# A change to a kernel

A Trainium2 kernel in raw Bass. Each change is traced through the code before it is run; then its result is given, and at the end why.

## The inputs

From the reference program:

~~~python
kernel_name = 'mk_adj_resnorm_d2_adj_r2_fa58e3'
~~~

The reference program's inputs, by name, type and shape:

~~~text
x: float32 [128, 128, 128]
adj: float32 [128, 128]
L0_gnn_Wg0: float32 [128, 128]
L0_gnn_bg0: float32 [128]
L0_gnn_Wg1: float32 [128, 128]
L0_gnn_bg1: float32 [128]
L0_gnn_Wih: float32 [4, 512, 128]
L0_gnn_Whh: float32 [4, 512, 128]
L0_gnn_bih: float32 [4, 512]
L0_gnn_bhh: float32 [4, 512]
L1_gnn_W1: float32 [256, 128]
L1_gnn_b1: float32 [256]
L1_gnn_g1: float32 [256]
L1_gnn_be1: float32 [256]
L1_gnn_W2: float32 [128, 256]
L1_gnn_b2: float32 [128]
L1_gnn_g2: float32 [128]
L1_gnn_be2: float32 [128]
~~~

## The kernel

This version passes the check below. Parts that the changes do not touch are left out, as marked.

~~~python
import math
from contextlib import ExitStack
import numpy as np
import concourse.bass as bass
from concourse import mybir
F32 = mybir.dt.float32
F16 = mybir.dt.float16
F32R = mybir.dt.float32r
ALU = mybir.AluOpType
ACT = mybir.ActivationFunctionType
P = 128
BANK = 512
EPS = 1e-5
GB = 8
SKIPS = (2, 3, 4)
W_SCALE = 2.0 ** 6
A_SCALE = 2.0 ** 4
H_SCALE = 2.0 ** 14
GATES_FIRST = ("i", "g", "o")
GATES_NEXT = ("i", "g", "f", "o")
GATE_AT = {"i": 0, "f": 1, "g": 2, "o": 3}
LSTM_JOBS = [("lstm", 1, c) for c in range(2)] + [("lstm", p, k) for p in SKIPS for k in range(p)]
def gates_of(job):
    return GATES_FIRST if job[1] == 1 or job[2] == 0 else GATES_NEXT
def columns_of(job):
    return BANK if job[1] == 1 else GB * (P // job[1])
def matmul_us(columns, passes):
    return passes * (columns / 2.4 + 2.5) / 1e3
ROUNDED_US = 0.235
MIX_US = 2 * matmul_us(2 * P + 7, 1)
WIDE_US = 2 * matmul_us(2 * BANK, 1)
def vector_us(columns, rate=1):
    return (77 + columns / rate) / 960 - 0.01
def scalar_us(columns, pointers):
    return (51 + 93 * pointers + columns / 1.2) / 1e3
FRONT_PAIRED = 3
BACK_WIDE = 2
LAST_APART = True
def front_stage(paired=False):
    ops, bank_free = [], None
    for stage, parts, before in (("mix0", 4, None), ("lin0", 1, "mix0"), ("lin1", 4, "lin0"), ("mix1", 4, "lin1")):
# ... lines 42 to 57 left out
BANK_OF = {"i": 0, "g": 1, "f": 2, "o": 0}
def bank_of(job, gate):
    return 2 if gate == "o" and gates_of(job) == GATES_FIRST else BANK_OF[gate]
def bank_reader(job, gate):
    return [n for n in gates_of(job) if bank_of(job, n) == BANK_OF[gate]][-1]
# ... lines 63 to 121 left out
        after = ("back", "mixed_low", min(n, 1)) if wide else ("back", "z_stats", n - 1) if n else ("back", "mixed_low", 1)
# ... lines 123 to 141 left out
def count_signals():
    total, at = {}, {}
    for _, op, _, _ in front_stage() + lstm_stage() + back_stage():
        name = signal_of(op)
        if name:
            total[name] = total.get(name, 0) + 1
            at[op] = total[name]
    return total, at
EARLIER = {
# ... lines 151 to 160 left out
SIGNAL_US = {"PE": {"ACT": 0.21, "DVE": 0.2, "PE": 4.0}, "ACT": {"PE": 0.29, "DVE": 0.16},
             "DVE": {"PE": 0.18, "DVE": 0.13, "ACT": 0.13, "POOL": 0.16}, "POOL": {"DVE": 0.2}}
AHEAD = {("DVE", "odd"): 0.1, ("DVE", "even"): 0.1, ("DVE", "front"): 0.3, ("DVE", "back"): -0.15,
         ("ACT", "back"): 0.4}
AHEAD_KIND = {("ACT", "mix0", "out"): 0.75, ("ACT", "lin0", "out"): -0.05, ("ACT", "lstm", 3): 0.05,
              ("ACT", "back", "z_stored"): -0.15, ("DVE", "back", "residual"): 0.1, ("DVE", "back", "stats"): 0.05}
AHEAD_LAST = {("back", 3): 0.15, ("front", 1): 0.1, ("back", 1): -0.2, ("front", 0): -0.05, ("odd", 0): -0.05}
AHEAD_OP = {
# ... lines 169 to 280 left out
def ahead(engine, stream, op, from_last):
    kind = op[0][0:2] if isinstance(op[0], tuple) else op[0:2]
    return (AHEAD_OP.get((engine, stream, op), 0) + AHEAD.get((engine, stream), 0) + AHEAD_KIND.get((engine, *kind), 0)
            + AHEAD_LAST.get((stream, from_last), 0))
# ... lines 285 to 293 left out
    at = dict.fromkeys(queue, 0)
# ... lines 295 to 319 left out
def cut_order(halves):
    order = plan_order(halves)
    cuts = [t for t, q, op in order["PE"] if op == ("mix0", "product", 0, 0) and q % 2 == 0]
    chunks = {e: [[(q - 2 * k, op) for t, q, op in ops
                   if (k == 0 or t >= cuts[k]) and (k + 1 == len(cuts) or t < cuts[k + 1])]
                  for k in range(len(cuts))] for e, ops in order.items()}
    runs = [(k0, k1) for k0 in range(1, len(cuts)) for k1 in range(k0 + 1, len(cuts))
            if all(c[k] == c[k0] for c in chunks.values() for k in range(k0, k1))
            and all(q + 2 * k0 >= by for c in chunks.values() for q, op in c[k0] for by, _ in EARLIER.get(op, ()))]
    return chunks, max(runs, key=lambda r: r[1] - r[0])
def gnn_lstm_kernel(nc, x, adj, adjT, w0, b0_rep, w1, b1_rep, wih1, b_ih, b_hh, wr, gw1, gw2, vec1, vec2, out):
    HALVES = x.shape[0]
    GROUPS = HALVES // 2
    HW = GB * P
    CHUNKS = HALVES * 2
    PER, AT = count_signals()
    CHUNK_OF, (LOOP_FROM, LOOP_TO) = cut_order(HALVES)
    x1_dram = nc.dram_tensor("x1_kept", [HALVES, P, HW], F32, kind="Internal").ap()
    with ExitStack() as ctx:
        def sb(name, shape, dt=F32):
            return ctx.enter_context(nc.sbuf_tensor(name, shape, dt))
        def sem(name):
            return ctx.enter_context(nc.semaphore(name))
# ... lines 343 to 362 left out
        small = sb("small", [P, 16])
        neg_half = sb("neg_half", [P, GB])
        z = sb("z", [P, CHUNKS, 2, BANK])
        z_moments = sb("z_moments", [P, 2, CHUNKS, 6])
        x_front = sb("x_front", [P, 2, BANK])
        mixed = sb("mixed", [P, 2, BANK])
        h0T_at = nc.sbuf_base
        h0T = sb("h0T", [P, 2, BANK])
        h1_lo = nc.alloc_sbuf_tensor_at("h1_lo", [P, 2, BANK], F32R, offset=h0T_at)
        h1_hi = sb("h1_hi", [P, 2, BANK], F32R)
        def two(name, shape, dt=F32):
            return [sb(f"{name}{h}", shape, dt) for h in range(2)]
        h_hi = two("h_hi", [P, P, GB], F16)
        h_lo = two("h_lo", [P, P, GB], F16)
        s_hi = two("s_hi", [P, BANK], F16)
        s_lo = two("s_lo", [P, BANK], F16)
        acts = {n: two(f"gate_{n}", [P, BANK]) for n in "igfo"}
        cell = two("cell", [P, BANK])
        rows_sb = sb("rows_sb", [P, 2, BANK])
        normed_sb = sb("normed_sb", [P, 2, BANK])
        rows = rows_sb
        normed = normed_sb
        scale_diag, shift_diag, ones = (h0T[:, 0, n * P:(n + 1) * P] for n in range(3))
        shapes = (("bn", (GB, 6)), ("comb", (3, GB)), ("veps", (GB,)), ("rstd", (GB,)), ("mean_rstd", (GB,)))
        terms = {name: [sb(name, [P, *shape])[:]] for name, shape in shapes}
        for u in range(1, 4):
            at = 96 * (u - 1)
            for name, shape in shapes:
                size = math.prod(shape)
                t = acts["i"][0][:, at:at + size]
                terms[name].append(t.rearrange("p (a n) -> p a n", a=shape[0]) if len(shape) > 1 else t)
                at += size
        bn, comb, veps, rstd, mean_rstd = (terms[name] for name, _ in shapes)
        mv = sb("mv", [P, 2, 2])
        w_stage = z[:, 0:len(SKIPS), :, :]
        gw1_stage = z[:, len(SKIPS), 0, 0:2 * P].rearrange("p (j n) -> p j n", j=2)
        wih1_stage = z[:, len(SKIPS), 1, 0:3 * P].rearrange("p (j n) -> p j n", j=3)
        gate_bank = [[ctx.enter_context(nc.psum_tensor(f"gate_bank{h}{n}", [P, BANK], F32)) for n in range(3)]
                     for h in range(2)]
        front_bank = ctx.enter_context(nc.psum_tensor("front_bank", [P, BANK], F32))
        back_bank = ctx.enter_context(nc.psum_tensor("back_bank", [P, BANK], F32))
        setup_bank = gate_bank[1][2]
        row_bank = [gate_bank[0][0:2], gate_bank[1][0:2], [gate_bank[0][2], gate_bank[1][2]],
                    [front_bank, back_bank]]
        sem_adjT = sem("adjT_loaded")
# ... lines 408 to 425 left out
        S = {name: [sem(f"{name}{h}") for h in range(2)] if name in lstm_signals else sem(name) for name in PER}
# ... lines 427 to 436 left out
        last_z_stored = sem("last_z_stored")
        early_moments = sem("early_z_moments")
        sem_bn1 = sem("bn1_step")
        sem_bn1_pow = sem("bn1_pow")
        bn1_mean = sem("bn1_mean")
        r_ready = sem("r_ready")
        r_split = sem("r_split")
        r_high = sem("r_high")
        w2_ready = sem("w2_ready")
        z2_full = [sem(f"z2_full{m}") for m in range(4)]
        z2_kept = [sem(f"z2_kept{m}") for m in range(4)]
        z2_early = sem("early_z2_moments")
        sem_bn2 = sem("bn2_step")
        sem_bn2_pow = sem("bn2_pow")
        z2_terms = sem("z2_terms_ready")
        x1_back = sem("x1_back")
        x1_back_end = sem("x1_back_end")
        bn2_mean = sem("bn2_mean")
        y_full = [sem(f"y_full{u}") for u in range(4)]
        y_mom = [sem(f"y_moments{u}") for u in range(4)]
        y_rstd = [sem(f"y_rstd{u}") for u in range(4)]
        y_norm = [sem(f"y_normed{u}") for u in range(4)]
        y_last = sem("y_last_normed")
        y_here = sem("y_normed_by_vector")
        y_out = sem("y_stored")
        y_shift = [sem(f"y_shift{u}") for u in range(4)]
        def signal(ins, op, h):
            name = signal_of(op)
            ins.then_inc(S[name][h] if name in lstm_signals else S[name], 1)
        def wait(eng, op, g, h):
            name = signal_of(op)
            if name in lstm_signals:
                eng.wait_ge(S[name][h], g * PER[name] + AT[op])
            else:
                eng.wait_ge(S[name], g * (2 * PER[name]) + (h * PER[name] + AT[op]))
        def wait_earlier(eng, op, g, h, by):
            h_then = (h - by) % 2
            g_then = g + (h - by) // 2 if (h - by) // 2 else g
            if not (isinstance(g_then, int) and g_then < 0):
                wait(eng, op, g_then, h_then)
        def loads(g, h, extra=0):
            return g * 32 + (16 * h + 16 + extra)
        def run(eng, engine, emit):
            def chunk(k, at):
                for q, op in CHUNK_OF[engine][at]:
                    emit(op, k + q // 2 if q // 2 else k, q % 2)
            for k in range(LOOP_FROM):
                chunk(k, k)
            with eng.Fori(LOOP_FROM, LOOP_TO) as k:
                chunk(k, LOOP_FROM)
            for k in range(LOOP_TO, len(CHUNK_OF[engine])):
                chunk(k, k)
        def paired(g, h):
            return isinstance(g, int) and 2 * g + h < FRONT_PAIRED
        def wide(g, h):
            return isinstance(g, int) and 2 * g + h >= HALVES - BACK_WIDE
        def agg(n):
            both = rows[:, n, :].bitcast(F16)
            return both[:, 0:BANK], both[:, BANK:2 * BANK]
        def front_to(g, h, n):
            return back_bank if paired(g, h) and n == 1 else front_bank
        def back_to(g, h, n):
            return gate_bank[0][n - 1] if wide(g, h) and n else back_bank
# ... lines 500 to 502 left out
        TURN = 8
        FIRST_SPLIT, SPLIT = (7,), (2, 6, 7)
        FIRST_RELUS, RELU_ORDER = (0, 1, 2, 3, 4, 7, 5, 6), (2, 0, 1, 6, 3, 4, 7, 5)
        def split_parts(c, k, j):
            return 2 * k + j + 1 if isinstance(c, int) and c == 0 else (
                c * (2 * len(SPLIT)) + (2 * k + j + 1 - 2 * (len(SPLIT) - len(FIRST_SPLIT))))
        def turn_order(c):
            return (FIRST_SPLIT, FIRST_RELUS) if isinstance(c, int) and c == 0 else (SPLIT, RELU_ORDER)
# ... lines 511 to 514 left out
        LAST = HALVES // 4 - 1
        free_at_start = [z2_kept, y_norm]
        FIRST_LOADS, LOADS = 4, 8
        STAY_WARM = 20
        WARM_UP = 8
        block = ctx.enter_context(nc.Block())
        def flat(t):
            return t.rearrange("p a n -> p (a n)")
        def last_z_bank(n):
            return last_bank[(0, 2, 1, 3)[n]]
        def half_of(dram, g, h):
            if isinstance(g, int):
                return dram[2 * g + h]
            return dram[bass.ds(2 * g + h, 1)].rearrange("o p n -> p (o n)")
        def x1_at(g, h):
            return z[:, bass.ds(4 * g + 2 * h, 2), 1, :]
        @block.sync
        def _(sp):
            sp.dma_start(x_front[:, 0, :], x[0][:, 0:BANK]).then_inc(sem_x_first, 16)
            sp.dma_start(x_front[:, 1, :], x[0][:, BANK:2 * BANK]).then_inc(sem_x, 16)
            for dst, src in ((adj_sb[:], adj), (w0_sb[:], w0), (bias0[:], b0_rep),
                             (w1_sb[:], w1)):
                sp.dma_start(dst, src).then_inc(sem_first, 16)
            for dst, src in ((bias1[:], b1_rep), (lstm_bias[:], b_ih), (bhh_sb[:], b_hh), (wih1_stage, wih1),
                             (gw1_stage, gw1), (gw2_sb[:], gw2), (v1_sb[:], vec1), (v2_sb[:], vec2)):
                sp.dma_start(dst, src).then_inc(sem_loaded, 16)
            sp.dma_start(w_stage, wr).then_inc(sem_wr, 16)
            sp.dma_start(flat(rows[:]), x[0]).then_inc(sem_xb, 16)
            def next_front(g, h):
                wait(sp, ("mix0", "product", 1, 3), g, h)
                g_next, h_next = (g, 1) if h == 0 else (g + 1, 0)
                sp.dma_start(flat(x_front[:]), half_of(x, g_next, h_next)).then_inc(sem_x, 16)
            def back(g, h, more=True):
                wait(sp, ("back", "normed", 1), g, h)
                sp.dma_start(half_of(x1_dram, g, h), flat(normed[:])).then_inc(sem_kept, 16)
                if more:
                    wait(sp, ("back", "z", 3), g, h)
                    g_next, h_next = (g, 1) if h == 0 else (g + 1, 0)
                    sp.dma_start(flat(rows[:]), half_of(x, g_next, h_next)).then_inc(sem_xb, 16)
            for q in range(4):
                next_front(q // 2, q % 2)
# ... lines 556 to 562 left out
            back(GROUPS - 3, 1)
            for q in range(HALVES - 4, HALVES - 1):
                back(q // 2, q % 2, q + 2 < HALVES)
            sp.wait_ge(last_normed, 2)
            sp.dma_start(x1_dram[HALVES - 1], flat(normed[:])).then_inc(sem_kept, 16)
            sp.wait_ge(sem_kept, 16 * HALVES)
            def fetch_x1(g, h, signal):
                for c in range(2):
                    sp.wait_ge(z2_full[2 * h + c], g + 1)
                sp.dma_start(x1_at(g, h), half_of(x1_dram, g, h).rearrange("p (a n) -> p a n", a=2)
                             ).then_inc(signal, 16)
            with sp.Fori(0, GROUPS - 1) as g:
                for h in range(2):
                    fetch_x1(g, h, x1_back)
            for h in range(2):
                fetch_x1(GROUPS - 1, h, x1_back_end)
            def store(t, u):
                g, h = 2 * t + u // 2, u % 2
                sp.wait_ge(y_norm[u], t + 2)
                sp.dma_start(half_of(out, g, h).rearrange("p (a n) -> p a n", a=2), x1_at(g, h)).then_inc(y_out, 16)
            with sp.Fori(0, LAST) as t:
                for u in range(4):
                    store(t, u)
            for u in range(2):
                store(LAST, u)
            sp.wait_ge(y_here, 1)
            store(LAST, 2)
            for n in range(2):
                if n == 0:
                    sp.wait_ge(y_last, 1)
                else:
                    sp.wait_ge(y_here, 2)
                sp.dma_start(out[HALVES - 1][:, n * BANK:(n + 1) * BANK], z[:, CHUNKS - 2 + n, 1, :]
                             ).then_inc(y_out, 16)
            sp.wait_ge(y_out, 16 * (HALVES + 1))
        @block.gpsimd
        def _(pool):
            for pair in free_at_start:
                for s in pair:
                    pool.sem_inc(s, 1)
            nc.gpsimd.memset(ident[:], 0.0).then_inc(sem_ident, 1)
            nc.gpsimd.memset(neg_half[:], -0.5).then_inc(sem_ident, 1)
            pool.wait_ge(sem_ident, 2)
            nc.gpsimd.affine_select(out=ident[:], in_=ident[:], compare_op=ALU.not_equal, fill=1.0, base=0,
                                    pattern=[[-1, P]], channel_multiplier=1).then_inc(sem_ident, 1)
            pool.wait_ge(sem_degree, 4)
            nc.gpsimd.tensor_tensor(small[:, 3:4], small[:, 2:3], neg_half[:, 0:1], ALU.pow).then_inc(sem_setup_pool, 1)
            def emit(op, g, h):
                wait(pool, ("back", "moments", 2), g, h)
                signal(nc.gpsimd.tensor_tensor(rstd[0][:], veps[0][:], neg_half[:], ALU.pow), op, h)
            run(pool, "POOL", emit)
            for n in range(2):
                at = slice(4 * n, 4 * n + 4)
                pool.wait_ge(last_moments, 4 * n + 4)
                nc.gpsimd.tensor_tensor(rstd[0][:, at], veps[0][:, at], neg_half[:, at], ALU.pow).then_inc(last_rstd, 1)
            pool.wait_ge(sem_bn1, 2)
            nc.gpsimd.tensor_tensor(small[:, 6:8], small[:, 4:6], neg_half[:, 0:2], ALU.pow).then_inc(sem_bn1_pow, 1)
            for c in range(CHUNKS // TURN):
                split, relus = turn_order(c)
                for k, m in enumerate(split):
                    parts = r_parts[SPLIT.index(m)]
                    pool.wait_ge(r_ready, c * (2 * TURN) + (2 * relus.index(m) + 2))
                    if c > 1 or (c and m in FIRST_SPLIT):
                        pool.wait_ge(z2_full[m % 4], (c - 1) * (TURN // 4) + (m // 4 + 1))
                    for j in range(2):
                        nc.gpsimd.tensor_copy(parts[:, j, 0:BANK], z[:, c * TURN + m, j, :]).then_inc(r_high, 1)
                    for j in range(2):
                        pool.wait_ge(r_high, split_parts(c, k, j))
                        nc.gpsimd.tensor_tensor(parts[:, j, BANK:2 * BANK], z[:, c * TURN + m, j, :],
                                                parts[:, j, 0:BANK], ALU.subtract).then_inc(r_split, 1)
            pool.wait_ge(sem_bn2, 2)
            nc.gpsimd.tensor_tensor(small[:, 13:14], small[:, 12:13], neg_half[:, 0:1], ALU.pow).then_inc(sem_bn2_pow, 1)
            def row_powers(t, u, at=slice(0, GB), seen=0):
                first_twice = 1 if u == 0 and not seen and not (isinstance(t, int) and t == 0) else 0
                done = t + 1 + first_twice + seen
                pool.wait_ge(y_mom[u], 4 * done)
                nc.gpsimd.tensor_tensor(rstd[u][:, at], veps[u][:, at], neg_half[:, at], ALU.pow).then_inc(y_rstd[u], 1)
                pool.wait_ge(y_rstd[u], done)
                nc.gpsimd.tensor_tensor(mean_rstd[u][:, at], comb[u][:, 2, at], rstd[u][:, at], ALU.mult
                                        ).then_inc(y_shift[u], 1)
            row_powers(0, 0, slice(0, 4))
            row_powers(0, 0, slice(4, 8), 1)
            for u in range(1, 4):
                row_powers(0, u)
            for t in range(1, LAST + 1):
                for u in range(4):
                    row_powers(t, u)
        def window(t, p, k):
            nw = P // p
            return t[:, k:k + p * (nw - 1) + 1:p, :]
        def by_node(t):
            return t.rearrange("p (w b) -> p w b", b=GB)
        @block.tensor
        def _(pe):
            mm = nc.tensor.matmul
            def keep_warm(bank, count):
                for _ in range(count):
                    mm(bank[:], s_hi[0][:, 0:P], s_hi[0][:], start=True, stop=True)
# ... lines 661 to 778 left out
                def high_part(dst, w, v, start):
                    mm(dst, w[0], v[0], start=start, stop=False)
                    mm(dst, w[1], v[0], start=False, stop=False)
# ... lines 782 to 830 left out
            def z2_turn(c):
                split, relus = turn_order(c)
                for m in range(TURN):
                    to = z2_bank[m % 4][:]
                    pe.wait_ge(z2_kept[m % 4], c * (TURN // 4) + (m // 4 + 1))
                    if m in split:
                        parts = r_parts[SPLIT.index(m)]
                        pe.wait_ge(r_split, split_parts(c, split.index(m), 1))
                        for j in range(2):
                            high, low = parts[:, j, 0:BANK], parts[:, j, BANK:2 * BANK]
                            mm(to, w2_hi[:, j, :], high, start=(j == 0), stop=False)
                            mm(to, w2_lo[:, j, :], high, start=False, stop=False)
                            last = mm(to, w2_hi[:, j, :], low, start=False, stop=(j == 1))
                    else:
                        for j in range(2):
                            pe.wait_ge(r_ready, c * (2 * TURN) + (2 * relus.index(m) + j + 1))
                            last = mm(to, gw2_sb[:, j, :],
                                      z[:, bass.ds(c * TURN + m, 1), j, :].rearrange("p o n -> p (o n)"),
                                      start=(j == 0), stop=(j == 1))
                    last.then_inc(z2_full[m % 4], 1)
            z2_turn(0)
            with pe.Fori(1, CHUNKS // TURN) as c:
                z2_turn(c)
            def x1_rows(t, u, n, first):
                return mm(row_bank[u][n][:], ident[:],
                          z[:, bass.ds(8 * t + (2 * u + n), 1), 1, :].rearrange("p o n -> p (o n)"),
                          start=first, stop=not first, skip_group_check=True)
            def shift_in(to, stop=False):
                for b in range(4):
                    last = mm(to[:, b * P:(b + 1) * P], ones, shift_diag, start=False, stop=stop and b == 3,
                              skip_group_check=True)
                return last
            def z2_rows(t, u, n, b, stop):
                at = slice(b * P, (b + 1) * P)
                return mm(row_bank[u][n][:, at],
                          z[:, 8 * t + 2 * u + n, 0, at], scale_diag,
                          start=False, stop=stop, skip_group_check=True)
            def rows_out(t, u, x1_there=()):
                pe.wait_ge(y_norm[u], t + 1)
                for n in range(2):
                    if n not in x1_there:
                        x1_rows(t, u, n, True)
                    shift_in(row_bank[u][n])
                    for b in range(4):
                        last = z2_rows(t, u, n, b, b == 3)
                    last.then_inc(y_full[u], 1)
            pe.wait_ge(x1_back, 16 * (HALVES - 2))
            for u in range(2):
                pe.wait_ge(z2_kept[u], CHUNKS // 4 + 1)
            for u, n in ((0, 0), (0, 1), (1, 0)):
                x1_rows(0, u, n, True)
            for m in range(2, 4):
                pe.wait_ge(z2_kept[m], CHUNKS // 4 + 1)
            pe.wait_ge(z2_terms, 2)
            for b in range(4):
                z2_rows(0, 0, 0, b, False)
            pe.wait_ge(z2_terms, 3)
            for n in range(2):
                if n:
                    for b in range(4):
                        z2_rows(0, 0, n, b, False)
                shift_in(row_bank[0][n], True).then_inc(y_full[0], 1)
            rows_out(0, 1, (0,))
            for u in range(2, 4):
                rows_out(0, u)
            pe.wait_ge(x1_back_end, 32)
            for t in range(1, HALVES // 4):
                for u in range(4):
                    rows_out(t, u)
        @block.scalar
        def _(act):
            activation = nc.scalar.activation
            act.dma_start(adjT_sb[:], adjT).then_inc(sem_adjT, 16)
            act.wait_ge(sem_zeros, 1)
            activation(small[:, 0:1], s_hi[0][:, 0:1], ACT.Sigmoid)
            def weights_high(s):
                activation(w_hi[:, s], w_stage[:, s], ACT.Copy, scale=W_SCALE).then_inc(sem_high, 1)
            def first_weights():
                act.wait_ge(sem_wr, 16)
                weights_high(0)
            def other_weights():
                weights_high(1)
                weights_high(2)
                activation(gw1_hi[:], gw1_stage, ACT.Copy, scale=W_SCALE).then_inc(sem_high, 1)
            first_pair = {(0, ("mix1", "out", 1)): first_weights, (1, ("lin0", "out", 1)): other_weights}
            def emit(op, g, h):
                emit_one(op, g, h)
                if isinstance(g, int) and g == 0 and (h, op) in first_pair:
                    first_pair[h, op]()
            def emit_one(op, g, h):
                if isinstance(op[0], tuple):
                    job, what = op[0:2]
                    n = columns_of(job)
# ... lines 924 to 965 left out
            for n in range(2):
                act.wait_ge(last_mix, n + 1)
                activation(agg(n)[0], last_mix_bank[n][:], ACT.Copy).then_inc(last_mixed, 1)
            for n in range(4):
                act.wait_ge(last_z_stats, n + 1)
# ... lines 971 to 975 left out
            def relus(c):
                for m in turn_order(c)[1]:
                    for j in range(2):
                        at = z[:, bass.ds(c * TURN + m, 1), j, :].rearrange("p o n -> p (o n)")
                        activation(at, at, ACT.Relu, bias=small[:, 10 + j:11 + j], scale=small[:, 8 + j:9 + j]
                                   ).then_inc(r_ready, 1)
            relus(0)
            with act.Fori(1, CHUNKS // TURN) as c:
                relus(c)
            def normed_rows(t, u, first=0, count=GB):
                for k in range(first, first + count):
                    n, b = k // 4, k % 4
                    at = z[:, bass.ds(8 * t + (2 * u + n), 1), 1, b * P:(b + 1) * P]
                    ins = activation(at.rearrange("p o n -> p (o n)"), row_bank[u][n][:, b * P:(b + 1) * P],
                                     ACT.Identity, bias=mean_rstd[u][:, k:k + 1], scale=rstd[u][:, k:k + 1])
                return ins
            for n in range(2):
                act.wait_ge(y_shift[0], n + 1)
                ins = normed_rows(0, 0, 4 * n, 4)
            ins.then_inc(y_norm[0], 1)
            for u in range(1, 4):
                act.wait_ge(y_shift[u], 1)
                normed_rows(0, u).then_inc(y_norm[u], 1)
            with act.Fori(1, LAST) as t:
                for u in range(4):
                    act.wait_ge(y_shift[u], t + 1 + (u == 0))
                    normed_rows(t, u).then_inc(y_norm[u], 1)
            for u in range(4):
                act.wait_ge(y_shift[u], LAST + 1 + (u == 0))
                normed_rows(LAST, u, 0, GB if u < 2 else 4).then_inc(y_last if u == 3 else y_norm[u], 1)
        @block.vector
        def _(dve):
            ve = nc.vector
            ve.memset(s_hi[0][:], 0.0).then_inc(sem_zeros, 1)
            dve.wait_ge(sem_adjT, 16)
            dve.wait_ge(sem_first, 16 * FIRST_LOADS)
            dve.wait_ge(sem_ident, 3)
            scratch = normed_sb
            ve.tensor_copy(ident16[:], ident[:])
            ve.tensor_tensor(scratch[:, 0, 0:P], adj_sb[:], ident[:], ALU.mult)
            ve.tensor_tensor(scratch[:, 0, P:2 * P], adj_sb[:], adjT_sb[:], ALU.add)
            ve.tensor_tensor(adj_sb[:], adj_sb[:], ident[:], ALU.add).then_inc(sem_degree, 1)
            dve.wait_ge(sem_degree, 1)
            ve.tensor_tensor(scratch[:, 1, 0:P], scratch[:, 0, P:2 * P], scratch[:, 0, 0:P], ALU.subtract
                             ).then_inc(sem_degree, 1)
            dve.wait_ge(sem_degree, 2)
            ve.reduce_sum(small[:, 1:2], scratch[:, 1, 0:P], mybir.AxisListType.X).then_inc(sem_degree, 1)
            dve.wait_ge(sem_degree, 3)
            ve.tensor_scalar_add(small[:, 2:3], small[:, 1:2], 1.0).then_inc(sem_degree, 1)
# ... lines 1025 to 1027 left out
            def over4(t):
                return t[:].unsqueeze(1).broadcast_to([P, 4, P])
            def split_input_weights():
                dve.wait_ge(sem_loaded, 16 * LOADS)
                ve.tensor_copy(wih1_hi[:], wih1_stage).then_inc(sem_wih, 1)
                dve.wait_ge(sem_wih, 1)
                ve.tensor_tensor(wih1_lo[:], wih1_stage, wih1_hi[:].bitcast(F32), ALU.subtract).then_inc(sem_wih, 1)
                ve.tensor_tensor(lstm_bias[:], lstm_bias[:], bhh_sb[:], ALU.add).then_inc(sem_setup, 1)
                dve.wait_ge(sem_setup_pool, 1)
                ve.tensor_scalar(normed_sb[:, 1, P:2 * P], ident[:], small[:, 3:4], None, ALU.mult).then_inc(sem_setup, 1)
            def split_weights(s):
                if s == 0:
                    dve.wait_ge(sem_wr, 16)
                dve.wait_ge(sem_high, s + 1)
                for m in range(2):
                    last = ve.scalar_tensor_tensor(out=w_lo[:, s, m, :], in0=w_stage[:, s, m, :], scalar=W_SCALE,
                                                   in1=w_hi[:, s, m, :], op0=ALU.mult, op1=ALU.subtract)
                last.then_inc(sem_split, 1)
            def prepare_back():
                dve.wait_ge(sem_high, 4)
                ve.scalar_tensor_tensor(out=gw1_lo[:], in0=gw1_stage, scalar=W_SCALE, in1=gw1_hi[:], op0=ALU.mult,
                                        op1=ALU.subtract).then_inc(sem_split, 1)
            def scale_ahat():
                dve.wait_ge(sem_setup_pe, 2)
                ve.tensor_scalar(ahatT[:], setup_bank[:, 0:P], small[:, 3:4], A_SCALE, ALU.mult, ALU.mult).then_inc(sem_ahat, 1)
# ... lines 1053 to 1083 left out
            def row_stats(t, bn_t, n):
                for b in range(4):
                    last = ve.bn_stats(bn_t[:, 4 * n + b, :], t[:, b * P:(b + 1) * P])
                return last
# ... lines 1088 to 1100 left out
            def normalize(src, dst, comb_t, rstd_t, n):
                for b in range(4 * n, 4 * n + 4):
                    at = slice(b * P, (b + 1) * P)
                    last = ve.tensor_scalar(flat(dst[:])[:, at], flat(src[:])[:, at], comb_t[:, 2, b:b + 1],
                                            rstd_t[:, b:b + 1], ALU.subtract, ALU.mult)
                return last
            def back_rows(op, g, h):
# ... lines 1108 to 1120 left out
                elif what == "normed":
                    if n == 0:
                        wait(dve, ("back", "rstd"), g, h)
                        if isinstance(g, int):
                            if 2 * g + h > 0:
# ... lines 1126 to 1175 left out
            def early_aggregate(j):
                ve.bn_aggr(mv[:, j, :], z_moments[:, j, 0:CHUNKS - 2, :].rearrange("p c s -> p (c s)")
                           ).then_inc(early_moments, 1)
            wait(dve, ("back", "z_stats", 3), GROUPS - 1, 0)
            dve.wait_ge(sem_x, 16 * HALVES)
            for n in range(2):
                at = slice(4 * n, 4 * n + 4)
                dve.wait_ge(last_tokens, n + 1)
                ve.scalar_tensor_tensor(out=rows[:, n, :], in0=last_mix_bank[n][:], scalar=1.0 / H_SCALE,
                                        in1=x_front[:, n, :], op0=ALU.mult, op1=ALU.add).then_inc(last_residual, 1)
                dve.wait_ge(last_residual, n + 1)
                row_stats(rows[:, n, :], bn[0], n).then_inc(last_moments, 1)
                for step in range(3):
                    dve.wait_ge(last_moments, 4 * n + step + 1)
                    row_moments(bn[0][:, at, :], comb[0][:, :, at], veps[0][:, at], step).then_inc(last_moments, 1)
            dve.wait_ge(sem_kept, 16 * (HALVES - 1))
            for n in range(2):
                dve.wait_ge(last_rstd, n + 1)
                normalize(rows, normed, comb[0], rstd[0], n).then_inc(last_normed, 1)
            for n in range(2):
                early_aggregate(n)
                dve.wait_ge(last_mixed, n + 1)
                high, low = agg(n)
                ve.tensor_tensor(low, last_mix_bank[n][:], high, ALU.subtract).then_inc(last_low, 1)
            dve.wait_ge(early_moments, 2)
            ve.memset(z_moments[:, :, CHUNKS - 3, 3:4], BANK * (CHUNKS - 2.0))
# ... lines 1202 to 1209 left out
            for j in range(2):
                last = ve.bn_aggr(mv[:, j, :], z_moments[:, j, :, :].rearrange("p c s -> p (c s)")[:, 6 * (CHUNKS - 2) - 3:])
            last.then_inc(sem_bn1, 1)
            dve.wait_ge(sem_bn1, 1)
            scale = 1.0 / (W_SCALE * A_SCALE)
            ve.tensor_scalar(small[:, 4:6], mv[:, 0:2, 1], scale ** 2, EPS, ALU.mult, ALU.add).then_inc(sem_bn1, 1)
            ve.scalar_tensor_tensor(out=small[:, 14:16], in0=mv[:, 0:2, 0], scalar=-scale, in1=v1_sb[:, 0, :],
                                    op0=ALU.mult, op1=ALU.subtract).then_inc(bn1_mean, 1)
            dve.wait_ge(bn1_mean, 1)
            ve.tensor_tensor(small[:, 12:14], small[:, 14:16], v1_sb[:, 1, :], ALU.mult).then_inc(bn1_mean, 1)
            dve.wait_ge(bn1_mean, 2)
            dve.wait_ge(sem_bn1_pow, 1)
            ve.tensor_tensor(small[:, 8:10], small[:, 6:8], v1_sb[:, 1, :], ALU.mult)
            for j in range(2):
                last = ve.scalar_tensor_tensor(out=small[:, 10 + j:11 + j], in0=small[:, 12 + j:13 + j],
                                               scalar=small[:, 6 + j:7 + j], in1=v1_sb[:, 2, j:j + 1],
                                               op0=ALU.mult, op1=ALU.add)
            last.then_inc(sem_bn1, 1)
            ve.memset(ones, 1.0).then_inc(z2_terms, 1)
            ve.tensor_scalar(gw2_sb[:], gw2_sb[:], W_SCALE, None, ALU.mult).then_inc(w2_ready, 1)
            dve.wait_ge(w2_ready, 1)
            ve.tensor_copy(w2_hi, gw2_sb[:]).then_inc(w2_ready, 1)
            dve.wait_ge(w2_ready, 2)
            ve.tensor_tensor(w2_lo, gw2_sb[:], w2_hi, ALU.subtract).then_inc(w2_ready, 1)
            def z2_stats(c, m):
                dve.wait_ge(z2_full[m], c + 1)
                return ve.bn_stats(z_moments[:, 0, bass.ds(4 * c + m, 1), :].rearrange("p o s -> p (o s)"), z2_bank[m][:])
            def keep_z2(c, m):
                ve.tensor_scalar(z[:, bass.ds(4 * c + m, 1), 0, :].rearrange("p o n -> p (o n)"),
                                 z2_bank[m][:], 1.0 / W_SCALE, v2_sb[:, 0:1], ALU.mult, ALU.add).then_inc(z2_kept[m], 1)
            def z2_triples(c):
                return z_moments[:, 0, :, :].rearrange("p c s -> p (c s)")[:, max(6 * c - 3, 0):]
            def early_z2(c0, c1, turn):
                dve.wait_ge(z2_early, 3 * turn + 1)
                ve.bn_aggr(mv[:, 0, :], z2_triples(c0)[:, 0:6 * (c1 - c0) + (3 if c0 else 0)]).then_inc(z2_early, 1)
                dve.wait_ge(z2_early, 3 * turn + 2)
                ve.memset(z_moments[:, 0, c1 - 1, 3:4], float(BANK * c1))
                ve.tensor_copy(z_moments[:, 0, c1 - 1, 4:5], mv[:, 0, 0:1])
                ve.tensor_scalar(z_moments[:, 0, c1 - 1, 5:6], mv[:, 0, 1:2], float(BANK * c1), None, ALU.mult
                                 ).then_inc(z2_early, 1)
            QUARTERS = CHUNKS // 4
            with dve.Fori(0, QUARTERS // 2) as c:
                for m in range(4):
                    z2_stats(c, m)
# ... lines 1254 to 1276 left out
            ve.scalar_tensor_tensor(out=small[:, 14:15], in0=mv[:, 0, 0:1], scalar=-1.0 / W_SCALE, in1=v2_sb[:, 0:1],
                                    op0=ALU.mult, op1=ALU.subtract).then_inc(bn2_mean, 1)
            dve.wait_ge(bn2_mean, 1)
            ve.tensor_tensor(small[:, 15:16], small[:, 14:15], v2_sb[:, 1:2], ALU.mult).then_inc(bn2_mean, 1)
# ... lines 1281 to 1284 left out
            ve.scalar_tensor_tensor(out=small[:, 2:3], in0=small[:, 15:16], scalar=small[:, 13:14], in1=v2_sb[:, 2:3],
                                    op0=ALU.mult, op1=ALU.add).then_inc(sem_bn2, 1)
            def row_steps(bn_t, comb_t, veps_t, step):
                mean_e, m2_e, mean_o, m2_o = (bn_t[:, :, n] for n in (1, 2, 4, 5))
                apart, m2, minus_mean = (comb_t[:, n, :] for n in range(3))
                if step == 0:
                    ve.scalar_tensor_tensor(out=m2, in0=m2_e, scalar=P * EPS, in1=m2_o, op0=ALU.add, op1=ALU.add)
                    return ve.tensor_tensor(apart, mean_e, mean_o, ALU.subtract)
                if step == 1:
                    ve.scalar_tensor_tensor(out=minus_mean, in0=apart, scalar=-0.5, in1=mean_o, op0=ALU.mult,
                                            op1=ALU.subtract)
                    return ve.scalar_tensor_tensor(out=veps_t, in0=apart, scalar=0.25, in1=apart, op0=ALU.mult,
                                                   op1=ALU.mult)
                return ve.scalar_tensor_tensor(out=veps_t, in0=m2, scalar=1.0 / P, in1=veps_t, op0=ALU.mult,
                                               op1=ALU.add)
            def row_terms(t, u, sets=range(2), seen=0, between=()):
                first_twice = 1 if u == 0 and not seen and not (isinstance(t, int) and t == 0) else 0
                at = slice(4 * sets[0], 4 * sets[-1] + 4)
                for n in sets:
                    dve.wait_ge(y_full[u], 2 * t + n + 1)
                    last = row_stats(row_bank[u][n], bn[u], n)
                last.then_inc(y_mom[u], 1)
                for step in range(3):
                    dve.wait_ge(y_mom[u], 4 * (t + first_twice + seen) + step + 1)
                    row_steps(bn[u][:, at, :], comb[u][:, :, at], veps[u][:, at], step).then_inc(y_mom[u], 1)
                    if between:
                        between[step]()
            dve.wait_ge(sem_bn2, 3)
            for k, to in enumerate((scale_diag, shift_diag)):
                ve.tensor_scalar(to, ident[:], small[:, 1 + k:2 + k], None, ALU.mult).then_inc(z2_terms, 1)
            row_terms(0, 0, (0,))
            row_terms(0, 0, (1,), 1)
            for u in range(1, 4):
                row_terms(0, u)
            with dve.Fori(1, LAST) as t:
                for u in range(4):
                    row_terms(t, u)
            for u in range(4):
                row_terms(LAST, u)
            for u in range(2, 4):
                dve.wait_ge(y_shift[u], LAST + 1)
                for b in range(4):
                    last = ve.tensor_scalar(z[:, 8 * LAST + 2 * u + 1, 1, b * P:(b + 1) * P],
                                            row_bank[u][1][:, b * P:(b + 1) * P], rstd[u][:, 4 + b:5 + b],
                                            mean_rstd[u][:, 4 + b:5 + b], ALU.mult, ALU.add)
                last.then_inc(y_here, 1)
        return nc
INPUTS = ("x", "adj", "adjT", "w0", "b0_rep", "w1", "b1_rep", "wih1", "b_ih", "b_hh", "wr", "gw1", "gw2",
          "vec1", "vec2")
def kernel(**inputs):
    import concourse.bacc as bacc
    from concourse.bass_utils import run_bass_kernel_spmd
    a = {k: np.asarray(v) for k, v in inputs.items()}
    x = a["x"]
    nb = x.shape[0]
    wih, whh = a["L0_gnn_Wih"], a["L0_gnn_Whh"]
    laid = {
        "x": x.reshape(nb // GB, GB, P, P).transpose(0, 2, 1, 3).reshape(nb // GB, P, GB * P),
        "adj": a["adj"],
        "adjT": a["adj"].T,
        "w0": a["L0_gnn_Wg0"],
        "b0_rep": np.broadcast_to(a["L0_gnn_bg0"][None, :], (P, P)),
        "w1": a["L0_gnn_Wg1"],
        "b1_rep": np.broadcast_to(a["L0_gnn_bg1"][None, :], (P, P)),
        "wih1": np.stack([wih[0, GATE_AT[n] * P:(GATE_AT[n] + 1) * P].T for n in GATES_FIRST], axis=1),
        "b_ih": a["L0_gnn_bih"].reshape(4, 4, P).transpose(2, 0, 1),
# ... lines 1351 to 1359 left out
    for name in INPUTS:
        arrays[f"in_{name}"] = np.ascontiguousarray(laid[name])
        args.append(nc.dram_tensor(f"in_{name}", arrays[f"in_{name}"].shape, F32, kind="ExternalInput").ap())
    out = nc.dram_tensor("out", (nb // GB, P, GB * P), F32, kind="ExternalOutput").ap()
# ... lines 1364 to 1367 left out
~~~

## The check

Each version is built for the chip and then run in the instruction-level simulator with its race detector on. The run must end, and the outputs must be finite and agree with the reference within bounds. A version can fail by a data race, a semaphore race, a deadlock, NaN or inf, wrong values, a read of memory that it has not written, or a refusal by the build. The simulator fills memory that was never written with NaN and refuses most reads of bytes that still belong to an earlier tile.

## Change 1, to the kernel above

~~~diff
--- before.py
+++ after.py
@@ -6,6 +6,7 @@
 F32 = mybir.dt.float32
 F16 = mybir.dt.float16
 F32R = mybir.dt.float32r
+BF16 = mybir.dt.bfloat16
 ALU = mybir.AluOpType
 ACT = mybir.ActivationFunctionType
 P = 128
@@ -383,6 +384,8 @@
         rows = rows_sb
         normed = normed_sb
         scale_diag, shift_diag, ones = (h0T[:, 0, n * P:(n + 1) * P] for n in range(3))
+        shift_parts, part_weights = (h0T[:, 1, 0:P].bitcast(BF16)[:, n * P:(n + 1) * P] for n in range(2))
+        shift_left = h0T[:, 1, P:2 * P]
         shapes = (("bn", (GB, 6)), ("comb", (3, GB)), ("veps", (GB,)), ("rstd", (GB,)), ("mean_rstd", (GB,)))
         terms = {name: [sb(name, [P, *shape])[:]] for name, shape in shapes}
         for u in range(1, 4):
@@ -449,6 +452,8 @@
         sem_bn2 = sem("bn2_step")
         sem_bn2_pow = sem("bn2_pow")
         z2_terms = sem("z2_terms_ready")
+        shift_row = sem("shift_row_ready")
+        shift_split = sem("shift_split")
         x1_back = sem("x1_back")
         x1_back_end = sem("x1_back_end")
         bn2_mean = sem("bn2_mean")
@@ -457,7 +462,7 @@
         y_rstd = [sem(f"y_rstd{u}") for u in range(4)]
         y_norm = [sem(f"y_normed{u}") for u in range(4)]
         y_last = sem("y_last_normed")
-        y_here = sem("y_normed_by_vector")
+        y_here = [sem(f"y_normed_by_vector{u}") for u in range(4)]
         y_out = sem("y_stored")
         y_shift = [sem(f"y_shift{u}") for u in range(4)]
         def signal(ins, op, h):
@@ -585,13 +590,13 @@
                     store(t, u)
             for u in range(2):
                 store(LAST, u)
-            sp.wait_ge(y_here, 1)
+            sp.wait_ge(y_here[2], LAST)
             store(LAST, 2)
             for n in range(2):
                 if n == 0:
                     sp.wait_ge(y_last, 1)
                 else:
-                    sp.wait_ge(y_here, 2)
+                    sp.wait_ge(y_here[3], LAST)
                 sp.dma_start(out[HALVES - 1][:, n * BANK:(n + 1) * BANK], z[:, CHUNKS - 2 + n, 1, :]
                              ).then_inc(y_out, 16)
             sp.wait_ge(y_out, 16 * (HALVES + 1))
@@ -855,7 +860,11 @@
                 return mm(row_bank[u][n][:], ident[:],
                           z[:, bass.ds(8 * t + (2 * u + n), 1), 1, :].rearrange("p o n -> p (o n)"),
                           start=first, stop=not first, skip_group_check=True)
-            def shift_in(to, stop=False):
+            def shift_in(to, parts, stop=False):
+                if parts:
+                    return mm(to[:].rearrange("p (b n) -> p b n", n=P), part_weights,
+                              shift_parts.rearrange("p (o n) -> p o n", o=1).broadcast_to((P, 4, P)),
+                              start=False, stop=stop, skip_group_check=True)
                 for b in range(4):
                     last = mm(to[:, b * P:(b + 1) * P], ones, shift_diag, start=False, stop=stop and b == 3,
                               skip_group_check=True)
@@ -865,12 +874,14 @@
                 return mm(row_bank[u][n][:, at],
                           z[:, 8 * t + 2 * u + n, 0, at], scale_diag,
                           start=False, stop=stop, skip_group_check=True)
-            def rows_out(t, u, x1_there=()):
+            def rows_out(t, u, x1_there=(), first=()):
                 pe.wait_ge(y_norm[u], t + 1)
                 for n in range(2):
                     if n not in x1_there:
                         x1_rows(t, u, n, True)
-                    shift_in(row_bank[u][n])
+                    if n not in first:
+                        pe.wait_ge(shift_split, 4)
+                    shift_in(row_bank[u][n], n not in first)
                     for b in range(4):
                         last = z2_rows(t, u, n, b, b == 3)
                     last.then_inc(y_full[u], 1)
@@ -881,20 +892,24 @@
                 x1_rows(0, u, n, True)
             for m in range(2, 4):
                 pe.wait_ge(z2_kept[m], CHUNKS // 4 + 1)
-            pe.wait_ge(z2_terms, 2)
+            pe.wait_ge(z2_terms, 3)
             for b in range(4):
                 z2_rows(0, 0, 0, b, False)
-            pe.wait_ge(z2_terms, 3)
+            pe.wait_ge(z2_terms, 4)
             for n in range(2):
                 if n:
                     for b in range(4):
                         z2_rows(0, 0, n, b, False)
-                shift_in(row_bank[0][n], True).then_inc(y_full[0], 1)
-            rows_out(0, 1, (0,))
+                shift_in(row_bank[0][n], False, True).then_inc(y_full[0], 1)
+                if n == 0:
+                    mm(row_bank[3][1][:, 0:P], ones, shift_diag, start=True, stop=True).then_inc(shift_row, 1)
+            rows_out(0, 1, (0,), (0,))
             for u in range(2, 4):
                 rows_out(0, u)
+            for u in range(4):
+                rows_out(1, u)
             pe.wait_ge(x1_back_end, 32)
-            for t in range(1, HALVES // 4):
+            for t in range(2, HALVES // 4):
                 for u in range(4):
                     rows_out(t, u)
         @block.scalar
@@ -989,6 +1004,8 @@
                     ins = activation(at.rearrange("p o n -> p (o n)"), row_bank[u][n][:, b * P:(b + 1) * P],
                                      ACT.Identity, bias=mean_rstd[u][:, k:k + 1], scale=rstd[u][:, k:k + 1])
                 return ins
+            act.wait_ge(shift_row, 1)
+            activation(shift_parts, row_bank[3][1][:, 0:P], ACT.Copy).then_inc(shift_split, 1)
             for n in range(2):
                 act.wait_ge(y_shift[0], n + 1)
                 ins = normed_rows(0, 0, 4 * n, 4)
@@ -996,13 +1013,19 @@
             for u in range(1, 4):
                 act.wait_ge(y_shift[u], 1)
                 normed_rows(0, u).then_inc(y_norm[u], 1)
+            def most_rows(t, u):
+                act.wait_ge(y_shift[u], t + 1 + (u == 0))
+                normed_rows(t, u, 0, 4)
+                act.wait_ge(y_here[u], t)
+                normed_rows(t, u, 4, 3).then_inc(y_norm[u], 1)
             with act.Fori(1, LAST) as t:
                 for u in range(4):
-                    act.wait_ge(y_shift[u], t + 1 + (u == 0))
-                    normed_rows(t, u).then_inc(y_norm[u], 1)
-            for u in range(4):
-                act.wait_ge(y_shift[u], LAST + 1 + (u == 0))
-                normed_rows(LAST, u, 0, GB if u < 2 else 4).then_inc(y_last if u == 3 else y_norm[u], 1)
+                    most_rows(t, u)
+            for u in range(2):
+                most_rows(LAST, u)
+            for u in range(2, 4):
+                act.wait_ge(y_shift[u], LAST + 1)
+                normed_rows(LAST, u, 0, 4).then_inc(y_last if u == 3 else y_norm[u], 1)
         @block.vector
         def _(dve):
             ve = nc.vector
@@ -1226,6 +1249,8 @@
                                                op0=ALU.mult, op1=ALU.add)
             last.then_inc(sem_bn1, 1)
             ve.memset(ones, 1.0).then_inc(z2_terms, 1)
+            ve.memset(part_weights[0:64], 1.0 / 64)
+            ve.memset(part_weights[64:128], 1.0 / 32).then_inc(z2_terms, 1)
             ve.tensor_scalar(gw2_sb[:], gw2_sb[:], W_SCALE, None, ALU.mult).then_inc(w2_ready, 1)
             dve.wait_ge(w2_ready, 1)
             ve.tensor_copy(w2_hi, gw2_sb[:]).then_inc(w2_ready, 1)
@@ -1309,25 +1334,45 @@
                     row_steps(bn[u][:, at, :], comb[u][:, :, at], veps[u][:, at], step).then_inc(y_mom[u], 1)
                     if between:
                         between[step]()
+            def rows_here(t, u, first=GB - 1):
+                dve.wait_ge(y_shift[u], t + 1 + (u == 0))
+                for k in range(first, GB):
+                    at = slice((k - 4) * P, (k - 3) * P)
+                    last = ve.tensor_scalar(z[:, bass.ds(8 * t + (2 * u + 1), 1), 1, at].rearrange("p o n -> p (o n)"),
+                                            row_bank[u][1][:, at], rstd[u][:, k:k + 1], mean_rstd[u][:, k:k + 1],
+                                            ALU.mult, ALU.add)
+                last.then_inc(y_here[u], 1)
+            shift_there = row_bank[3][1][:, 0:P]
+            def split_middle():
+                dve.wait_ge(shift_split, 1)
+                ve.tensor_tensor(shift_left[96:128], shift_there[96:128], shift_parts[96:128], ALU.subtract
+                                 ).then_inc(shift_split, 1)
+            def split_left():
+                dve.wait_ge(shift_split, 2)
+                ve.tensor_tensor(shift_parts[64:128], shift_there[64:128], shift_parts[64:128], ALU.subtract
+                                 ).then_inc(shift_split, 1)
+            def split_last():
+                dve.wait_ge(shift_split, 3)
+                ve.tensor_tensor(shift_parts[96:128], shift_left[96:128], shift_parts[96:128], ALU.subtract
+                                 ).then_inc(shift_split, 1)
             dve.wait_ge(sem_bn2, 3)
             for k, to in enumerate((scale_diag, shift_diag)):
                 ve.tensor_scalar(to, ident[:], small[:, 1 + k:2 + k], None, ALU.mult).then_inc(z2_terms, 1)
-            row_terms(0, 0, (0,))
+            row_terms(0, 0, (0,), 0, (split_middle, split_left, split_last))
             row_terms(0, 0, (1,), 1)
             for u in range(1, 4):
                 row_terms(0, u)
+            row_terms(1, 0)
             with dve.Fori(1, LAST) as t:
-                for u in range(4):
+                for u in range(1, 4):
                     row_terms(t, u)
-            for u in range(4):
+                    rows_here(t, u - 1)
+                row_terms(t + 1, 0)
+                rows_here(t, 3)
+            for u in range(1, 4):
                 row_terms(LAST, u)
-            for u in range(2, 4):
-                dve.wait_ge(y_shift[u], LAST + 1)
-                for b in range(4):
-                    last = ve.tensor_scalar(z[:, 8 * LAST + 2 * u + 1, 1, b * P:(b + 1) * P],
-                                            row_bank[u][1][:, b * P:(b + 1) * P], rstd[u][:, 4 + b:5 + b],
-                                            mean_rstd[u][:, 4 + b:5 + b], ALU.mult, ALU.add)
-                last.then_inc(y_here, 1)
+                rows_here(LAST, u - 1, GB - 1 if u < 3 else 4)
+            rows_here(LAST, 3, 4)
         return nc
 INPUTS = ("x", "adj", "adjT", "w0", "b0_rep", "w1", "b1_rep", "wih1", "b_ih", "b_hh", "wr", "gw1", "gw2",
           "vec1", "vec2")
~~~

### Trace

1. The hunks in order.
- `BF16` is added.
- New views of `h0T[:, 1]`: `shift_parts` (bf16, bytes 0–255), `part_weights` (bf16, bytes 256–511), `shift_left` (fp32, bytes 512–1023).
- New semaphores `shift_row` and `shift_split`; `y_here` becomes four.
- SP waits `y_here[2] >= LAST` and `y_here[3] >= LAST`.
- PE: `shift_in` gains one bf16 matmul with a step-0 moving operand; `rows_out` waits `shift_split >= 4`; the `z2_terms` waits become 3 and 4; a new matmul writes `row_bank[3][1][:, 0:P]`, which is `back_bank`; turn 1 moves before the `x1_back_end` wait.
- ACT copies `back_bank` into `shift_parts`; `most_rows` does blocks 0–6 and waits on `y_here[u]`.
- DVE: two memsets, three split steps, `rows_here` for block 7 (or 4–7), reordered loop.

2. `z2_terms` counts: ones gives 1, `part_weights` 2, `scale_diag` 3, `shift_diag` 4. PE waits 3 before `z2_rows` and 4 before `shift_in` and the new matmul. The increments come from one strict-FIFO queue, and the counts agree. The memset of partitions 0:64 has no increment of its own; the next DVE instruction carries it.

3. Earlier use of `h0T[:, 1]`: it is `h0T`/`h1_lo` storage of the front stage. The `ones` memset just before writes side 0 of the same tensor, after DVE has waited on the last back-stage signals (`last_tokens`, `last_mixed`), which PE raises after all its front work. The front stage is over for both sides. Whether `w2_hi`, `w2_lo` or `r_parts` alias `h0T[:, 1]` is decided in left-out lines.

4. Arithmetic. `ones.T @ shift_diag` puts the shift row s on all 128 partitions. ACT writes hi = bf16(s) everywhere. `split_middle` writes s − hi in fp32 on 96:128. `split_left` writes mid = bf16(s − hi) on 64:128. `split_last` writes lo = (s − hi) − mid on 96:128. Weighted sum: 64·hi/64 + 32·mid/32 + 32·lo/32 = hi + mid + lo ≈ s. Both SBUF inputs of `split_last` start at partition 96; the other two steps take one PSUM input. The output is 512 fp32 columns, one bank. The Trainium skill does not say whether a step-0 moving operand is accepted.

5. The `shift_split` chain, tested for a cycle. DVE runs `row_terms(0,0,(0,))`: it waits `y_full[0] >= 1`, and `split_middle` waits `shift_split >= 1`. PE issues the new matmul straight after the first `y_full[0]` increment with no further wait. ACT waits `shift_row >= 1` after its relus and before any `y_shift` wait. Values 1, 2, 3, 4 each follow a wait on the one before. PE waits for 4 first at `rows_out(0,1)`, n=1, and DVE needs nothing later from PE to reach 4. No cycle.

6. `back_bank` reuse. The new matmul follows PE's waits on all four `z2_kept` at `CHUNKS // 4 + 1`, so any z2 use of that bank has been read out. Its readers are ACT, then DVE after `shift_split >= 1`, so they are serial. The next write, `x1_rows(0,3,1,True)`, comes after PE's wait for 4, and `start=True` resets the bits. That place is closed.

7. `y_here` counts. `rows_here(t,u)` runs for t = 1..LAST, so it leaves `y_here[u]` at t. ACT waits `>= t`; SP waits `>= LAST` for u = 2, 3. `y_norm[u]` starts at 1 and is t+2 after turn t, except at LAST, u = 3, where ACT raises `y_last` instead. `store(t,u)` waits t+2, and for t ≥ 1 that increment follows ACT's `y_here` wait, so block 7 is covered. Could `y_here[u]` step to t+1 before ACT's wait for t? `rows_here(t+1,u)` needs `y_shift` of turn t+1, which needs `y_full`, which needs PE's `y_norm[u] >= t+2`, raised after that wait. It cannot.

8. PSUM sharing of `row_bank[u][1]` between ACT and DVE. The Trainium skill page "PSUM — Partial Sum Buffer" states that two engines reading one bank and quadrant together collide. In `most_rows`, ACT reads bank 0 for blocks 0–3, waits `y_here[u] >= t`, then reads bank 1. DVE's `rows_here` has finished by then. DVE reads bank 0 only in `row_stats`, which precedes `y_shift`. For LAST, u = 2, 3, ACT reads only bank 0 and DVE only bank 1. PE's overwrite at t+1 waits on `y_norm`, which covers both readers.

9. Deadlock in the reordered DVE loop. Trip t=1: `row_terms(1,1)` needs `y_full[1]`, so `y_norm[1] >= 2` from ACT's turn 0, which needs only `y_shift[1] >= 1`. `rows_here(1,0)` waits `y_shift[0] >= 3`; Pool gives 1, 2 at t=0 and 3 at t=1. `row_terms(2,0)` needs `y_norm[0] >= 3` from `most_rows(1,0)`, which needs `y_here[0] >= 1`, already issued. `rows_here(1,3)` follows. Pool's `row_powers(1,3)` precedes `(2,0)`. Middle trips repeat this. The last trip t = LAST−1 issues `row_terms(LAST,0)`, and the tail covers u = 1..3. `y_mom[0]` waits: `first_twice` is 1 for the int 1 and for the register `t + 1`, giving 4·(t+1)+step+1, which matches the extra four from t=0.

10. Term buffers. Does `row_terms(t+1,u)` overwrite what turn t still reads? It waits `y_full[u]` of t+1, behind `y_norm[u]` of turn t, behind ACT's reads, `y_here` and Pool's `y_shift`. Pool's next `rstd[u]` write waits `y_mom` of t+1, later still. `rows_here` reads `rstd` and `mean_rstd` after `y_shift`, and Pool waits on `y_rstd` before that multiply. Ordered.

11. The moved `x1_back_end` wait. Turn t reads chunks 8t..8t+7, which are halves 4t..4t+3. `x1_back_end` covers halves HALVES−2 and HALVES−1, which belong to turn LAST. Turn 1 is covered by `x1_back >= 16 * (HALVES - 2)` only if LAST ≥ 2. HALVES is not printed as a number. The passing code has `CHUNKS = 2·HALVES` with `pe.Fori(1, CHUNKS // TURN)` and `act.Fori(1, LAST)`; the latter is non-empty only for LAST ≥ 2, and the SP lines prefetch four halves and finish with `GROUPS - 3`. These point to HALVES of 12 or more, though `z` at 4 KiB per chunk bounds it above.

12. SBUF writes to `z[..., 1, :]`. DVE writes columns 384–511 of chunk 8t+2u+1; ACT writes columns 0–383 of it. They are disjoint and also ordered by `y_here`. PE's read `x1_rows` of that chunk precedes `y_full[u]`, which DVE waited on in `row_terms(t,u)`; matmuls complete in program order per the Trainium skill page "TensorE: Matmul & The Clock Gate". At LAST, u=2, SP waits `y_here[2] >= LAST` and `y_norm[2] >= LAST+2`, both reached.

13. Weighing. No count, cycle or bank overlap fails in the printed lines. The riskiest new access is ACT's read of `row_bank[u][1]` beside `rows_here`, closed by `act.wait_ge(y_here[u], t)`. What remains open is the builder's view of the broadcast bf16 operand, two more plus three more semaphores, register use in the DVE loop, and aliasing in left-out lines. The forecast is a pass.

Verdict before the run: it passes the check (chance of passing: 77 in 100).

### Result

The version passed the check. It also gave the right result on a Trainium2 chip.

## Why change 1 passed

A near version failed with a data race:

~~~text
PsumBankConflict: PSUM bank conflict (core 0): DVE READ(gate_bank01) and the earlier Activation READ(gate_bank01) both use PSUM bank 1, partitions 0-31, and nothing orders them: the earlier instruction is Activation instruction #1102 and engine DVE is only synchronized with Activation instructions through #1079.
Prior Instruction I-6406 : ACT Activation out=[dt.float32@z_set:R[Activation_tmp_6404][[32768, 128], [1, 128]]] in=[dt.float32@gate_bank01_set+256:[[512, 128], [1, 128]], dt.float32@mean_rstd_set+6:[[8, 128], [1, 1]], dt.float32@rstd_set+6:[[8, 128], [1, 1]], 0] func=ActivationFunctionType.Identity  update:S[y_normed0]++1
[cut]
~~~

From that version to this one (the hunks that bear on the fault; 3 others are left out):

~~~diff
--- before.py
+++ after.py
@@ -1017,11 +1014,17 @@
                 act.wait_ge(y_shift[u], 1)
                 normed_rows(0, u).then_inc(y_norm[u], 1)
+            def most_rows(t, u):
+                act.wait_ge(y_shift[u], t + 1 + (u == 0))
+                normed_rows(t, u, 0, 4)
+                act.wait_ge(y_here[u], t)
+                normed_rows(t, u, 4, 3).then_inc(y_norm[u], 1)
             with act.Fori(1, LAST) as t:
                 for u in range(4):
-                    act.wait_ge(y_shift[u], t + 1 + (u == 0))
-                    normed_rows(t, u, 0, GB - 1).then_inc(y_norm[u], 1)
-            for u in range(4):
-                act.wait_ge(y_shift[u], LAST + 1 + (u == 0))
-                normed_rows(LAST, u, 0, GB - 1 if u < 2 else 4).then_inc(y_last if u == 3 else y_norm[u], 1)
+                    most_rows(t, u)
+            for u in range(2):
+                most_rows(LAST, u)
+            for u in range(2, 4):
+                act.wait_ge(y_shift[u], LAST + 1)
+                normed_rows(LAST, u, 0, 4).then_inc(y_last if u == 3 else y_norm[u], 1)
         @block.vector
         def _(dve):
~~~

The tightest place is `row_bank[u][1]`, which ACT and DVE now both read in one turn: ACT blocks 4–6, DVE block 7 in `rows_here`. Both start from the same `y_shift[u]` value, so that wait alone does not order them. The rule comes from the Trainium skill page "PSUM — Partial Sum Buffer": two engines on one bank and quadrant collide, read against read and on disjoint columns too. The message agrees.

`most_rows` keeps them apart. ACT runs `normed_rows(t, u, 0, 4)` on bank 0, then `act.wait_ge(y_here[u], t)`, then `normed_rows(t, u, 4, 3)`.

The near version ran `normed_rows(t, u, 0, GB - 1)` with no such wait. I-6406 reads `gate_bank01` at +256 with `rstd` at +6 and increments `y_normed0`. That is u = 0 (`row_bank[0][1]`), k = 6, b = 2, column 2·128 = 256, the last block of that call. The DVE instruction is cut; it is likely `rows_here(t, 0)` reading columns 384–511.

In the original kernel DVE normalised rows of `row_bank` only at LAST, u = 2, 3, where ACT's count of 4 kept it on bank 0. Because `y_norm[u]` now follows the `y_here` wait, PE's overwrite and SP's store are covered as well, except at LAST, u = 2, 3, where SP waits on `y_here` itself.

The trace in hindsight. Step 8 decided it, naming the `y_here` wait before ACT's bank 1 reads. Step 7 showed that `y_norm` covers block 7, but it said so for every t ≥ 1: at LAST, u = 2, ACT raises `y_norm[2]` without waiting on `y_here`, and the store is covered by SP's own wait, which step 12 names. Step 12's column split likewise does not hold at LAST, u = 2, 3, where DVE writes all of that chunk. Step 3 was wrong that PE raises `last_mixed`: the printed ACT line `activation(agg(n)[0], last_mix_bank[n][:], ACT.Copy).then_inc(last_mixed, 1)` raises it, after a wait on `last_mix`. None of these slips changes the forecast. Step 3 rested on left-out aliasing of `w2_hi`, `w2_lo` and `r_parts`, and on left-out PE lines. Step 6 rested on the left-out `z2_bank`. Step 11 guessed LAST ≥ 2 from loop bounds. The pass settles, for these inputs, that the step-0 bf16 moving operand builds, that five more semaphores fit, and that no aliasing fault or early x1 read was flagged. The chip run gave right values.

To carry over. When a change splits the evacuation of one PSUM bank and quadrant between ScalarE and VectorE, check that one engine waits on the other's completion before its first read there; a shared upstream wait and disjoint columns do not order them. Then check that the signal releasing the bank follows both readers.
